# A change to a kernel

A Trainium2 kernel in Tile for eight cores. Each change is traced through the code before it is run; then its result is given, and at the end why.

## The inputs

From the reference program:

~~~python
kernel_name = 'mk_prb_d1_jaxref_r4_2d5e0e'
~~~

The reference program's inputs, by name, type and shape, before any split over the cores:

~~~text
L0_attn_x: bfloat16 [2, 2048, 512]
L0_attn_Wq: bfloat16 [16, 32, 32]
L0_attn_Wdkv: bfloat16 [16, 128, 32]
L0_attn_Wuk: bfloat16 [16, 128, 32]
L0_attn_Wuv: bfloat16 [16, 128, 32]
L0_attn_ln_g: bfloat16 [16, 128]
L0_attn_ln_b: bfloat16 [16, 128]
L0_attn_Wo_h: bfloat16 [16, 32, 32]
L0_attn_Wo: bfloat16 [512, 512]
L0_attn_bo: bfloat16 [512]
L0_ffn_gate_w: bfloat16 [512, 8]
L0_ffn_gate_b: bfloat16 [8]
L0_ffn_expert_w: bfloat16 [8, 512, 512]
L0_ffn_expert_b: bfloat16 [8, 512]
~~~

## The kernel

This version passes the check below. Lines that stand in the diff are not repeated here, as marked.

~~~python
import math
import concourse.bass as bass
from concourse import mybir
F32 = mybir.dt.float32
BF = mybir.dt.bfloat16
AF = mybir.ActivationFunctionType
ALU = mybir.AluOpType
AX = mybir.AxisListType
ET = mybir.EngineType
RG = [list(range(8))]
EPS = 1e-5
def input_shard_spec():
    hd = ("core_a", "core_b")
    return {
        "L0_attn_x": ("hbm", None, None),
        "L0_attn_Wq": (hd, None, None),
        "L0_attn_Wdkv": (hd, None, None),
        "L0_attn_Wuk": (hd, None, None),
        "L0_attn_Wuv": (hd, None, None),
        "L0_attn_ln_g": (hd, None),
        "L0_attn_ln_b": (hd, None),
        "L0_attn_Wo_h": (hd, None, None),
    }
def kernel(tc, ins, outs):
    from contextlib import ExitStack
    with ExitStack() as ctx:
        _body(ctx, tc, ins, outs)
def _body(ctx, tc, ins, outs):
    nc = tc.nc
    x = ins["L0_attn_x"]
    out = outs[0]
    const = ctx.enter_context(tc.sbuf_pool(name="const", bufs=1))
    work = ctx.enter_context(tc.sbuf_pool(name="work", bufs=3))
    pp = ctx.enter_context(tc.sbuf_pool(name="pp", bufs=8))
# ... lines 35 to 40 stand in the diff
        (eng or nc.sync).dma_start(
            out=xb[c][:, n0:n1, :],
            in_=x[0, 512 * c + 128 * n0 : 512 * c + 128 * n1, :].rearrange("(n p) d -> p n d", p=128),
        )
    def wload(name, pat, shape, eng=None):
        t = const.tile(shape, BF, name=name)
        (eng or nc.sync).dma_start(out=t[:], in_=pat)
        return t
    load_xb(0, nc.sync, 0, 2)
    load_xb(0, nc.scalar, 2, 4)
    wd = wload("wd", ins["L0_attn_Wdkv"][:, :, :].rearrange("h l d -> l h d"), [128, 4, 32])
    g4 = wload("g4", ins["L0_attn_ln_g"][:, :], [4, 128])
    wuk = wload("wuk", ins["L0_attn_Wuk"][:, :, :].rearrange("h l d -> l h d"), [128, 4, 32])
    wq = wload("wq", ins["L0_attn_Wq"][:, :, :].rearrange("h i j -> (h i) j"), [128, 32])
    wuv = wload("wuv", ins["L0_attn_Wuv"][:, :, :].rearrange("h l d -> l h d"), [128, 4, 32], nc.scalar)
    woh = wload("woh", ins["L0_attn_Wo_h"][:, :, :].rearrange("h i j -> (h i) j"), [128, 32], nc.scalar)
    b4 = wload("b4", ins["L0_attn_ln_b"][:, :], [4, 128], nc.scalar)
    load_xb(1)
    gw = wload("gw", ins["L0_ffn_gate_w"][:, :].rearrange("(k p) e -> p k e", p=128), [128, 4, 8])
    gb = wload("gb", ins["L0_ffn_gate_b"][:].partition_broadcast(128), [128, 8])
    we = [None] * 8
    be = [None] * 8
    ew = ins["L0_ffn_expert_w"]
    def load_we(e):
        we[e] = wload(f"we{e}", ew[e, :, :].rearrange("(k p) o -> p k o", p=128), [128, 4, 512])
        be[e] = wload(f"be{e}", ins["L0_ffn_expert_b"][e, :].partition_broadcast(128), [128, 512])
    load_we(0)
    bo = wload("bo", ins["L0_attn_bo"][:].partition_broadcast(128), [128, 512])
    load_we(1)
    load_we(2)
    load_xb(2)
    load_we(3)
    wo = wload("wo", ins["L0_attn_Wo"][:, :].rearrange("(n p) f -> p n f", p=128), [128, 4, 512])
    load_we(4)
    load_we(5)
# ... lines 76 to 84 stand in the diff
        out=ident[:], in_=ident[:], compare_op=ALU.not_equal, fill=1.0, base=0,
        pattern=[[-1, 128]], channel_multiplier=1,
# ... lines 87 to 94 stand in the diff
    nc.vector.memset(bm4[:], 0.0)
    for h in range(4):
        nc.vector.memset(bm[32 * h : 32 * h + 32, 32 * h : 32 * h + 32], 1.0)
# ... lines 98 to 108 stand in the diff
    xn = const.tile([128, 16, 128], BF, name="xn")
    kk = const.tile([128, 16, 4, 32], BF, name="kk")
    pr = const.tile([128, 2048], BF, name="pr")
    snd = [const.tile([128, 8, 128], BF, name=f"snd{e}") for e in range(4)]
# ... lines 113 to 122 stand in the diff
        nc.vector.bn_aggr(mv[:, n, :], st[:])
    def st_rsq(n0, n1):
        nc.scalar.activation(rl[:, n0:n1], mv[:, n0:n1, 1], AF.Ln, bias=epst[:])
        nc.scalar.activation(rr[:, n0:n1], rl[:, n0:n1], AF.Exp, scale=-0.5)
    def st_xn(n0, n1):
        for n in range(n0, n1):
            nc.vector.tensor_scalar(
                xn[:, n, :], xb[n // 4][:, n % 4, bass.ds(gsel * 128, 128)], mv[:, n, 0:1], rr[:, n : n + 1],
                ALU.subtract, ALU.mult,
            )
    def st_B(n0, n1, bank, cp=None):
# ... lines 134 to 150 stand in the diff
        for n in range(n0, n1):
            nc.tensor.matmul(
# ... lines 153 to 171 stand in the diff
        for n in range(n0, n1):
            nc.tensor.transpose(
# ... lines 174 to 180 stand in the diff
            nc.tensor.matmul(
# ... lines 182 to 252 stand in the diff
            q0 = 256 * u + (128 if (j == u and i == 1) else 0)
            n = 256 * (u + 1) - q0
            for h in range(4):
                hs = slice(32 * h, 32 * h + 32)
                nc.tensor.matmul(
                    (sa, sb)[h // 2][:, h % 2, 256 * i : 256 * i + n],
                    kT[hs, 128 * kt : 128 * kt + 128], qT[hs, q0 : q0 + n],
                    start=True, stop=True, tile_position=(32 * h, 0),
                )
    def exps(u, j, sa, sb):
        W = 512 if j < u else 384
        P = []
        for s_ in (sa, sb):
            t = pp.tile([128, 2, 512], BF, name="P", tag="P")
            nc.scalar.activation(t[:, :, 0:W], s_[:, :, 0:W], AF.Exp)
            if j == u:
                v = t[:].rearrange("p h (i c) -> p h i c", i=2)[:, :, :, 0:128]
                nc.gpsimd.affine_select(
                    out=v, in_=v, pattern=[[0, 2], [0, 2], [1, 128]], compare_op=ALU.is_ge, fill=0.0,
                    base=0, channel_multiplier=-1,
                )
            P.append(t)
        return P
    groups = [(u, j) for u in range(8) for j in [u] + list(range(u))]
    G = len(groups)
# ... lines 278 to 375 stand in the diff
    woT = const.tile([128, 4, 512], BF, name="woT")
    def prep_wo(k, bank):
# ... lines 378 to 402 stand in the diff
            for h in range(4):
                for qb in range(2):
                    if j == u and i == 1:
                        if qb == 0:
                            continue
                        c0 = 256
                    else:
                        c0 = 256 * i + 128 * qb
                    nc.tensor.matmul(
                        acc[:, qb, h, :], P_[h // 2][:, h % 2, c0 : c0 + 128], V[:, kt, h, :],
                        start=(first and i == 0 and h == 0 and qb == 0), stop=(j == u - 1 or u == 0),
                        skip_group_check=True,
                    )
# ... lines 416 to 422 stand in the diff
            o[:], av[:, :, 0:32], rd[:].unsqueeze(2).broadcast_to([128, 8, 32]), ALU.mult
        )
        fo[u] = o
    def finish_T(u, bank):
        t = bank.bitcast(BF)
        of = fo[u][:].rearrange("p (b h) e -> p b (h e)", b=2)
# ... lines 429 to 435 stand in the diff
    def exchange(e):
        with tc.collective(replica_groups=RG, shared_outs=[rcv[e][:]], sems=1) as cc:
            (sem,) = cc.sems
            inc = cc.remote_dma_broadcast_einops(
                rcv[e][:], snd[e][:].rearrange("p s q -> p (s q)"), remote_sem=sem,
                rearrange="R p (S q) -> S p R q",
            )
            cc.wait_inc(sem, inc, acquire=[rcv[e][:]])
    def outproj(e, bank):
        rv = rcv[e][:].rearrange("p (g b) q -> p g b q", b=2)
        for g in range(4):
            nc.tensor.matmul(
# ... lines 448 to 454 stand in the diff
            inc = cc.remote_dma_broadcast_einops(
                evr[e][:], res[e][:], remote_sem=sem, repeat="R p f -> S p R f"
            )
            cc.wait_inc(sem, inc, acquire=[evr[e][:]])
        for b in range(2):
            nc.sync.dma_start(
# ... lines 461 to 507 stand in the diff
    for u in range(7):
# ... lines 509 to 559 stand in the diff
~~~

## The check

Each version is built for the chip and then run in the instruction-level simulator with its race detector on. The run must end, and the outputs must be finite and agree with the reference within bounds. A version can fail by a data race, a semaphore race, a deadlock, NaN or inf, wrong values, a read of memory that it has not written, or a refusal by the build. The simulator fills memory that was never written with NaN and refuses most reads of bytes that still belong to an earlier tile. Tile gives a tile its slot at its first write; tiles of one tag take their slots in the order in which the code first writes them, while other ready work may be reordered; a deadlock over slots is found when the kernel is built. The race detector takes semaphore waits and drains, with what follows from them, as order. Queue order serves between TensorE's matmuls and transposes, except in the row-tile case below; on another engine it does not order a compute instruction's write after an earlier compute instruction's read, whatever the distance. It also counts as data races, when nothing orders them, two engines on one PSUM bank and 32-partition quadrant, reads included; two matmuls from different row tiles of one tiling mode into one bank and quadrant; and two Pool instructions in which different Q7 cores both read or both write the same 16 partitions, the cores being counted from each operand's start partition. A wait on an engine's compute instruction covers its earlier compute instructions. Most reads of SBUF or PSUM bytes last written under another tensor's name are refused, padding included.

## Change 1, to the kernel above

~~~diff
--- before.py
+++ after.py
@@ -35,6 +35,9 @@
     ps_sc = ctx.enter_context(tc.psum_pool(name="ps_sc", bufs=3))
     ps_acc = ctx.enter_context(tc.psum_pool(name="ps_acc", bufs=1))
     ps_f = ctx.enter_context(tc.psum_pool(name="ps_f", bufs=1))
+    pid = nc.partition_id()
+    bsel = pid % 2
+    gsel = pid // 2
     nc.scalar.preload_act_table_set("natural_log_exp_and_others")
     xb = [const.tile([128, 4, 512], BF, name=f"xb{c}") for c in range(4)]
     def load_xb(c, eng=None, n0=0, n1=4):
@@ -76,9 +79,7 @@
     load_we(6)
     load_we(7)
     load_xb(3)
-    pid = nc.partition_id()
-    bsel = pid % 2
-    gsel = pid // 2
+    ctx.enter_context(tc.manual_schedule(engines={ET.PE, ET.Activation, ET.DVE, ET.Pool}))
     ident = const.tile([128, 128], BF, name="ident")
     nc.gpsimd.memset(ident[:], 0.0)
     nc.gpsimd.affine_select(
@@ -87,8 +88,6 @@
     )
     epst = const.tile([128, 1], F32, name="epst")
     nc.vector.memset(epst[:], EPS)
-    cen = const.tile([128, 128], BF, name="cen")
-    nc.vector.tensor_scalar(cen[:], ident[:], 1.0, -1.0 / 128, ALU.mult, ALU.add)
     bm = const.tile([128, 128], BF, name="bm")
     nc.vector.memset(bm[:], 0.0)
     bm4 = const.tile([128, 4], BF, name="bm4")
@@ -98,11 +97,12 @@
         nc.vector.memset(bm4[32 * h : 32 * h + 32, h : h + 1], 1.0)
     ones = const.tile([128, 128], BF, name="ones")
     nc.vector.memset(ones[:], 1.0)
+    cen = const.tile([128, 128], BF, name="cen")
+    nc.vector.tensor_scalar(cen[:], ident[:], 1.0, -1.0 / 128, ALU.mult, ALU.add)
     xnT = const.tile([128, 2048], BF, name="xnT")
     kT = const.tile([128, 2048], BF, name="kT")
     qT = const.tile([128, 2048], BF, name="qT")
     V = const.tile([128, 16, 4, 33], BF, name="V")
-    nc.gpsimd.memset(V[:, :, :, 32:33], 1.0)
     mv = const.tile([128, 16, 2], F32, name="mv")
     rr = const.tile([128, 16], F32, name="rr")
     rl = const.tile([128, 16], F32, name="rl")
@@ -113,10 +113,14 @@
     rcv = [const.tile([128, 8, 128], BF, name=f"rcv{e}") for e in range(4)]
     res = [const.tile([128, 512], BF, name=f"res{e}") for e in range(4)]
     evr = [const.tile([128, 8, 512], BF, name=f"evr{e}") for e in range(4)]
-    for e in range(4):
-        nc.gpsimd.memset(snd[e][:], 0.0)
     def scratch():
         return ps_sc.tile([128, 2, 512], F32, name="sc", tag="sc")
+    def sF():
+        return ps_f.tile([128, 512], F32, name="ft", tag="ft")[:]
+    def sA():
+        return ps_acc.tile([128, 512], F32, name="acc", tag="acc")[:]
+    def sS():
+        return scratch()[:, 0, :]
     def st_stats(n):
         st = work.tile([128, 6], F32, name="st")
         nc.vector.bn_stats(st[:], xb[n // 4][:, n % 4, :])
@@ -134,17 +138,17 @@
         t = bank.bitcast(BF)
         for n in range(n0, n1):
             nc.tensor.transpose(t[:, 128 * (n - n0) : 128 * (n - n0) + 128], xn[:, n, :], ident[:])
-        (cp or nc.vector.tensor_copy)(xnT[:, 128 * n0 : 128 * n1], t[:, 0 : 128 * (n1 - n0)])
+        return lambda: (cp or nc.vector.tensor_copy)(xnT[:, 128 * n0 : 128 * n1], t[:, 0 : 128 * (n1 - n0)])
     def st_C1(n0, n1, bank):
         cs = slice(128 * n0, 128 * n1)
         t = bank[:, 0 : 128 * (n1 - n0)]
         nc.tensor.matmul(t, Gb[:], xnT[:, cs], start=True, stop=True)
-        nc.vector.tensor_tensor(pr[:, cs], t, xnT[:, cs], ALU.mult)
+        return lambda: nc.vector.tensor_tensor(pr[:, cs], t, xnT[:, cs], ALU.mult)
     def st_C2(n0, n1, bank, cp=None):
         cs = slice(128 * n0, 128 * n1)
         t = bank[:, 0 : 128 * (n1 - n0)]
         nc.tensor.matmul(t, Qb[:], xnT[:, cs], start=True, stop=True)
-        (cp or nc.vector.tensor_copy)(qT[:, cs], t)
+        return lambda: (cp or nc.vector.tensor_copy)(qT[:, cs], t)
     vcs = {}
     def st_D(n0, n1, bank):
         m = 4 * (n1 - n0)
@@ -153,19 +157,25 @@
                 bank[:, 4 * (n - n0) : 4 * (n - n0) + 4], pr[:, 128 * n : 128 * n + 128], bm4[:],
                 start=True, stop=True,
             )
-        vc = work.tile([128, 16], F32, name="vc")
-        nc.vector.tensor_scalar(vc[:, 0:m], bank[:, 0:m], 0.0, EPS, ALU.max, ALU.add)
-        vcs[n0] = vc
-    def st_rk(n0, n1, eng=None):
+        def post():
+            vc = work.tile([128, 16], F32, name="vc")
+            nc.vector.tensor_scalar(vc[:, 0:m], bank[:, 0:m], 0.0, EPS, ALU.max, ALU.add)
+            vcs[n0] = vc
+        return post
+    rks = {}
+    def st_rk(n0, n1):
         m = 4 * (n1 - n0)
         vl = work.tile([128, 16], F32, name="vl")
         rk = work.tile([128, 16], F32, name="rk")
         nc.scalar.activation(vl[:, 0:m], vcs[n0][:, 0:m], AF.Ln)
         nc.scalar.activation(rk[:, 0:m], vl[:, 0:m], AF.Exp, scale=-0.5)
-        (eng or nc.gpsimd).tensor_tensor(
+        rks[n0] = rk
+    def st_kk(n0, n1, eng):
+        m = 4 * (n1 - n0)
+        eng.tensor_tensor(
             kk[:, n0:n1, :, :].rearrange("p n h d -> p (n h) d"),
             xn[:, n0:n1, :].rearrange("p n (h d) -> p (n h) d", h=4),
-            rk[:, 0:m].unsqueeze(2).broadcast_to([128, m, 32]), ALU.mult,
+            rks[n0][:, 0:m].unsqueeze(2).broadcast_to([128, m, 32]), ALU.mult,
         )
     def st_E(n0, n1, bank, cp=None):
         t = bank.bitcast(BF)
@@ -174,7 +184,7 @@
                 t[:, 128 * (n - n0) : 128 * (n - n0) + 128],
                 kk[:, n, :, :].rearrange("p h d -> p (h d)"), ident[:],
             )
-        (cp or nc.vector.tensor_copy)(kT[:, 128 * n0 : 128 * n1], t[:, 0 : 128 * (n1 - n0)])
+        return lambda: (cp or nc.vector.tensor_copy)(kT[:, 128 * n0 : 128 * n1], t[:, 0 : 128 * (n1 - n0)])
     def st_F(n0, n1, bank):
         m = n1 - n0
         for n in range(n0, n1):
@@ -182,71 +192,12 @@
                 bank[:, 128 * (n - n0) : 128 * (n - n0) + 128], kT[:, 128 * n : 128 * n + 128], Nb[:],
                 start=True, stop=True,
             )
-        nc.vector.tensor_tensor(
+        return lambda: nc.vector.tensor_tensor(
             V[:, n0:n1, :, 0:32],
             bank[:, 0 : 128 * m].rearrange("p (n h e) -> p n h e", n=m, h=4),
             cv[:].rearrange("p (h e) -> p h e", h=4).unsqueeze(1).broadcast_to([128, m, 4, 32]),
             ALU.add,
         )
-    for n in (0, 1):
-        st_stats(n)
-    st_rsq(0, 2)
-    st_xn(0, 2)
-    p = scratch()
-    nc.tensor.matmul(p[:, 0, 0:128], cen[:], wd[:].rearrange("p h d -> p (h d)"), start=True, stop=True)
-    wc = const.tile([128, 128], BF, name="wc")
-    nc.scalar.copy(wc[:], p[:, 0, 0:128])
-    p2 = scratch()
-    nc.tensor.matmul(p2[:, 0, 0:4], g4[:], ident[0:4, 0:4], start=True, stop=True)
-    nc.tensor.matmul(p2[:, 0, 4:8], b4[:], ident[0:4, 0:4], start=True, stop=True)
-    gbT = const.tile([128, 8], BF, name="gbT")
-    nc.scalar.copy(gbT[:], p2[:, 0, 0:8])
-    def masked(lhsT, rhs, name, scale=1.0):
-        q = scratch()
-        nc.tensor.matmul(q[:, 0, 0:128], lhsT, rhs, start=True, stop=True)
-        t = const.tile([128, 128], BF, name=name)
-        nc.vector.scalar_tensor_tensor(t[:], q[:, 0, 0:128], scale, bm[:], ALU.mult, ALU.mult)
-        return t
-    Gb = masked(wc[:], wc[:], "Gb", 1.0 / 128)
-    wcg = const.tile([128, 4, 32], BF, name="wcg")
-    nc.vector.tensor_tensor(
-        wcg[:], wc[:].rearrange("p (h d) -> p h d", h=4),
-        gbT[:, 0:4].unsqueeze(2).broadcast_to([128, 4, 32]), ALU.mult,
-    )
-    wcgf = wcg[:].rearrange("p h d -> p (h d)")
-    def blk(src, name):
-        t = const.tile([128, 4, 32], BF, name=name)
-        nc.gpsimd.tensor_tensor(
-            t[:], src[:].unsqueeze(1).broadcast_to([128, 4, 32]),
-            bm[:].rearrange("p (h d) -> p h d", h=4), ALU.mult,
-        )
-        return t[:].rearrange("p h d -> p (h d)")
-    wq_b = blk(wq, "wq_b")
-    woh_b = blk(woh, "woh_b")
-    def transp(src, name):
-        q = scratch()
-        qb = q[:, 0, :].bitcast(BF)
-        nc.tensor.transpose(qb[:, 0:128], src, ident[:])
-        t = const.tile([128, 128], BF, name=name)
-        nc.scalar.copy(t[:], qb[:, 0:128])
-        return t
-    s = scratch()
-    st_B(0, 2, s[:, 0, :])
-    wqT = transp(wq_b, "wqT")
-    T1 = masked(wuk[:].rearrange("p h d -> p (h d)"), wcgf, "T1")
-    s = scratch()
-    st_C1(0, 2, s[:, 0, :])
-    q = scratch()
-    nc.tensor.matmul(q[:, 0, 0:128], wqT[:], T1[:], start=True, stop=True)
-    Qb = const.tile([128, 128], BF, name="Qb")
-    nc.scalar.mul(Qb[:], q[:, 0, 0:128], 1.0 / math.sqrt(128.0))
-    s = scratch()
-    st_D(0, 2, s[:, 0, :])
-    st_rk(0, 2, nc.vector)
-    s = scratch()
-    st_C2(0, 2, s[:, 0, :], nc.scalar.copy)
-    s = scratch()
-    st_E(0, 2, s[:, 0, :])
     def scores(u, j, sa, sb):
         for i in range(2):
             kt = 2 * j + i
@@ -278,98 +229,64 @@
     SA = {}
     SB = {}
     P = {}
-    SA[0] = scratch()
-    SB[0] = scratch()
-    scores(*groups[0], SA[0], SB[0])
-    P[0] = exps(*groups[0], SA[0], SB[0])
-    for n in (2, 3):
-        st_stats(n)
-    st_rsq(2, 4)
-    st_xn(2, 4)
-    s = scratch()
-    st_B(2, 4, s[:, 0, :])
-    s = scratch()
-    st_C1(2, 4, s[:, 0, :])
-    st_C2(2, 4, s[:, 1, :])
-    s = scratch()
-    st_D(2, 4, s[:, 0, :])
-    st_rk(2, 4, nc.vector)
-    s = scratch()
-    st_E(2, 4, s[:, 0, :])
-    T2 = masked(wuv[:].rearrange("p h d -> p (h d)"), wcgf, "T2")
-    wohT = transp(woh_b, "wohT")
-    q = scratch()
-    nc.tensor.matmul(q[:, 0, 0:128], T2[:], wohT[:], start=True, stop=True)
-    Nb = const.tile([128, 128], BF, name="Nb")
-    nc.vector.tensor_copy(Nb[:], q[:, 0, 0:128])
-    q = scratch()
-    nc.tensor.matmul(q[:, 0, 0:4], wuv[:].rearrange("p h d -> p (h d)"), gbT[:, 4:8], start=True, stop=True)
-    bws = const.tile([128, 4], F32, name="bws")
-    nc.vector.tensor_tensor(bws[:], q[:, 0, 0:4], bm4[:], ALU.mult)
-    bw1 = const.tile([128, 1], F32, name="bw1")
-    nc.vector.reduce_sum(bw1[:], bws[:], axis=AX.X)
-    bwb = const.tile([128, 128], BF, name="bwb")
-    nc.vector.tensor_scalar(bwb[:], ones[:], bw1[:], None, ALU.mult)
-    q = scratch()
-    nc.tensor.matmul(q[:, 0, 0:128], bwb[:], wohT[:], start=True, stop=True)
-    cv = const.tile([128, 128], F32, name="cv")
-    nc.vector.tensor_copy(cv[:], q[:, 0, 0:128])
-    s = scratch()
-    st_F(0, 4, s[:, 0, :])
     own = {}
     S8 = const.tile([128, 8], F32, name="S8")
     def gate_sum(bank):
         for k in range(4):
             nc.tensor.matmul(bank[:, 0:8], ones[:], gw[:, k, :], start=(k == 0), stop=(k == 3))
-        nc.vector.tensor_copy(S8[:], bank[:, 0:8])
-    def own_dve(c):
+        return lambda: nc.vector.tensor_copy(S8[:], bank[:, 0:8])
+    def own_x(c):
+        xo = const.tile([128, 512], BF, name=f"xo{c}")
+        nc.vector.tensor_copy(xo[:], xb[c][:, bass.ds(gsel, 1), :].rearrange("p n d -> p (n d)"))
+        acc = const.tile([128, 512], F32, name=f"facc{c}")
+        nc.gpsimd.tensor_tensor(acc[:], xo[:], bo[:], ALU.add)
+        own[c] = dict(xo=xo, acc=acc)
+    def own_n(c):
         mo = const.tile([128, 2], F32, name=f"mo{c}")
         nc.vector.tensor_copy(mo[:, 0:1], mv[:, 4 * c : 4 * c + 4, 0][:, bass.ds(gsel, 1)])
         nc.vector.tensor_copy(mo[:, 1:2], rr[:, 4 * c : 4 * c + 4][:, bass.ds(gsel, 1)])
-        xo = const.tile([128, 512], BF, name=f"xo{c}")
-        nc.vector.tensor_copy(xo[:], xb[c][:, bass.ds(gsel, 1), :].rearrange("p n d -> p (n d)"))
         xno = const.tile([128, 512], BF, name=f"xno{c}")
-        nc.vector.tensor_scalar(xno[:], xo[:], mo[:, 0:1], mo[:, 1:2], ALU.subtract, ALU.mult)
-        acc = const.tile([128, 512], F32, name=f"facc{c}")
-        nc.gpsimd.tensor_tensor(acc[:], xo[:], bo[:], ALU.add)
-        own[c] = dict(mo=mo, xo=xo, xno=xno, acc=acc)
-    def own_T(c, key, bank):
+        nc.vector.tensor_scalar(xno[:], own[c]["xo"][:], mo[:, 0:1], mo[:, 1:2], ALU.subtract, ALU.mult)
+        own[c].update(mo=mo, xno=xno)
+    def own_T(c, key, bank, cp=None):
         t = bank.bitcast(BF)
         for k in range(4):
             nc.tensor.transpose(t[:, 128 * k : 128 * k + 128], own[c][key][:, 128 * k : 128 * k + 128], ident[:])
         d = const.tile([128, 512], BF, name=f"{key}T{c}")
-        nc.vector.tensor_copy(d[:], t[:, 0:512])
         own[c][key + "T"] = d
+        return lambda: (cp or nc.vector.tensor_copy)(d[:], t[:, 0:512])
     def own_gate(c, bank):
         rT, mo = own[c]["xoT"], own[c]["mo"]
         for k in range(4):
             nc.tensor.matmul(
                 bank[:, 0:8], rT[:, 128 * k : 128 * k + 128], gw[:, k, :], start=(k == 0), stop=(k == 3)
             )
-        lg = work.tile([128, 8], F32, name="lg")
-        nc.vector.scalar_tensor_tensor(lg[:], S8[:], mo[:, 0:1], bank[:, 0:8], ALU.mult, ALU.subtract)
-        nr = work.tile([128, 1], F32, name="nr")
-        nc.vector.tensor_scalar(nr[:], mo[:, 1:2], -1.0, None, ALU.mult)
-        lg2 = work.tile([128, 8], F32, name="lg2")
-        nc.vector.scalar_tensor_tensor(lg2[:], lg[:], nr[:], gb[:], ALU.mult, ALU.add)
-        m8 = work.tile([128, 8], F32, name="m8")
-        nc.vector.max(m8[:], lg2[:])
-        w = const.tile([128, 8], F32, name=f"w{c}")
-        nc.vector.tensor_scalar(w[:], lg2[:], m8[:, 1:2], 0.5, ALU.is_ge, ALU.mult)
-        own[c]["w"] = w
+        def post():
+            lg = work.tile([128, 8], F32, name="lg")
+            nc.vector.scalar_tensor_tensor(lg[:], S8[:], mo[:, 0:1], bank[:, 0:8], ALU.mult, ALU.subtract)
+            nr = work.tile([128, 1], F32, name="nr")
+            nc.vector.tensor_scalar(nr[:], mo[:, 1:2], -1.0, None, ALU.mult)
+            lg2 = work.tile([128, 8], F32, name="lg2")
+            nc.vector.scalar_tensor_tensor(lg2[:], lg[:], nr[:], gb[:], ALU.mult, ALU.add)
+            m8 = work.tile([128, 8], F32, name="m8")
+            nc.vector.max(m8[:], lg2[:])
+            w = const.tile([128, 8], F32, name=f"w{c}")
+            nc.vector.tensor_scalar(w[:], lg2[:], m8[:, 1:2], 0.5, ALU.is_ge, ALU.mult)
+            own[c]["w"] = w
+        return post
     ft = {}
     def ffn_mm(c, e, ks):
         if 0 in ks:
-            ft[(c, e)] = ps_f.tile([128, 512], F32, name="ft", tag="ft")
+            ft[(c, e)] = sF()
         t = ft[(c, e)]
         xT = own[c]["xnoT"]
         for k in ks:
-            nc.tensor.matmul(t[:], xT[:, 128 * k : 128 * k + 128], we[e][:, k, :], start=(k == 0), stop=(k == 3))
+            nc.tensor.matmul(t, xT[:, 128 * k : 128 * k + 128], we[e][:, k, :], start=(k == 0), stop=(k == 3))
     def ffn_post(c, e):
-        t = ft[(c, e)]
+        t = ft.pop((c, e))
         acc = own[c]["acc"]
         z = work.tile([128, 512], BF, name="z")
-        nc.vector.tensor_tensor(z[:], t[:], be[e][:], ALU.add)
+        nc.vector.tensor_tensor(z[:], t, be[e][:], ALU.add)
         y = work.tile([128, 512], BF, name="y")
         nc.vector.tensor_scalar(y[:], z[:], 0.0, own[c]["w"][:, e : e + 1], ALU.max, ALU.mult)
         nc.gpsimd.tensor_tensor(acc[:], acc[:], y[:], ALU.add)
@@ -378,25 +295,7 @@
         t = bank.bitcast(BF)
         for n in range(4):
             nc.tensor.transpose(t[:, 128 * n : 128 * n + 128], wo[:, n, 128 * k : 128 * k + 128], ident[:])
-        nc.vector.tensor_copy(woT[:, k, :], t[:, 0:512])
-    for n in range(4, 8):
-        st_stats(n)
-    st_rsq(4, 8)
-    st_xn(4, 8)
-    s = scratch()
-    st_B(4, 8, s[:, 0, :])
-    s = scratch()
-    st_C1(4, 8, s[:, 0, :])
-    st_C2(4, 8, s[:, 1, :])
-    s = scratch()
-    st_D(4, 8, s[:, 0, :])
-    own_dve(0)
-    s = scratch()
-    own_T(0, "xno", s[:, 0, :])
-    own_T(0, "xo", s[:, 1, :])
-    s = scratch()
-    gate_sum(s[:, 0, :])
-    own_gate(0, s[:, 1, :])
+        return lambda: nc.vector.tensor_copy(woT[:, k, :], t[:, 0:512])
     def pv(u, j, P_, acc, first):
         for i in range(2):
             kt = 2 * j + i
@@ -416,7 +315,7 @@
     fo = {}
     def finish_dve(u, acc):
         rd = work.tile([128, 8], F32, name="rd")
-        av = acc[:].rearrange("p b h e -> p (b h) e")
+        av = acc.rearrange("p b h e -> p (b h) e")
         nc.vector.reciprocal(rd[:], av[:, :, 32])
         o = work.tile([128, 8, 32], BF, name="o")
         nc.vector.tensor_tensor(
@@ -429,7 +328,7 @@
         for b in range(2):
             nc.tensor.transpose(t[:, 128 * b : 128 * b + 128], of[:, b, :], ident[:])
         h = 2 * (u % 2)
-        nc.vector.tensor_copy(
+        return lambda: nc.vector.tensor_copy(
             snd[u // 2][:].rearrange("p (g b) q -> p g b q", b=2)[:, h : h + 2, bass.ds(bsel, 1), :],
             t[:, 0:256].rearrange("p (g b q) -> p g b q", g=2, b=1),
         )
@@ -448,7 +347,7 @@
                 bank, rv[:, g, bass.ds(bsel, 1), :].rearrange("p b q -> p (b q)"), woT[:, g, :],
                 start=(g == 0), stop=(g == 3),
             )
-        nc.vector.tensor_tensor(res[e][:], bank, own[e]["acc"][:], ALU.add)
+        return lambda: nc.vector.tensor_tensor(res[e][:], bank, own[e]["acc"][:], ALU.add)
     def gather(e):
         with tc.collective(replica_groups=RG, shared_outs=[evr[e][:]], sems=1) as cc:
             (sem,) = cc.sems
@@ -461,47 +360,167 @@
                 out=out[b, 512 * e : 512 * e + 512, :].rearrange("(g q) d -> q g d", q=128),
                 in_=evr[e][:].rearrange("p (g b) d -> p g b d", b=2)[:, :, b, :],
             )
+    nc.gpsimd.memset(V[:, :, :, 32:33], 1.0)
+    for n in (0, 1):
+        st_stats(n)
+    st_rsq(0, 2)
+    st_stats(2)
+    p = sF()
+    nc.tensor.matmul(p[:, 0:128], cen[:], wd[:].rearrange("p h d -> p (h d)"), start=True, stop=True)
+    wc = const.tile([128, 128], BF, name="wc")
+    nc.scalar.copy(wc[:], p[:, 0:128])
+    p2 = sA()
+    nc.tensor.matmul(p2[:, 0:4], g4[:], ident[0:4, 0:4], start=True, stop=True)
+    gbT = const.tile([128, 8], BF, name="gbT")
+    nc.scalar.copy(gbT[:, 0:4], p2[:, 0:4])
+    st_xn(0, 2)
+    def masked(bank, lhsT, rhs, name, scale=1.0):
+        nc.tensor.matmul(bank[:, 0:128], lhsT, rhs, start=True, stop=True)
+        t = const.tile([128, 128], BF, name=name)
+        nc.vector.scalar_tensor_tensor(t[:], bank[:, 0:128], scale, bm[:], ALU.mult, ALU.mult)
+        return t
+    def blk(src, name):
+        t = const.tile([128, 4, 32], BF, name=name)
+        nc.gpsimd.tensor_tensor(
+            t[:], src[:].unsqueeze(1).broadcast_to([128, 4, 32]),
+            bm[:].rearrange("p (h d) -> p h d", h=4), ALU.mult,
+        )
+        return t[:].rearrange("p h d -> p (h d)")
+    def transp(bank, src, name):
+        qb = bank.bitcast(BF)
+        nc.tensor.transpose(qb[:, 0:128], src, ident[:])
+        t = const.tile([128, 128], BF, name=name)
+        nc.scalar.copy(t[:], qb[:, 0:128])
+        return t
+    wq_b = blk(wq, "wq_b")
+    woh_b = blk(woh, "woh_b")
+    for e in range(4):
+        nc.gpsimd.memset(snd[e][:], 0.0)
+    b = st_B(0, 2, sS(), nc.scalar.copy)
+    Gb = masked(sS(), wc[:], wc[:], "Gb", 1.0 / 128)
+    wcg = const.tile([128, 4, 32], BF, name="wcg")
+    nc.vector.tensor_tensor(
+        wcg[:], wc[:].rearrange("p (h d) -> p h d", h=4),
+        gbT[:, 0:4].unsqueeze(2).broadcast_to([128, 4, 32]), ALU.mult,
+    )
+    wcgf = wcg[:].rearrange("p h d -> p (h d)")
+    b()
+    wqT = transp(sS(), wq_b, "wqT")
+    b = st_C1(0, 2, sF())
+    T1 = masked(sA(), wuk[:].rearrange("p h d -> p (h d)"), wcgf, "T1")
+    b()
+    q = sS()
+    nc.tensor.matmul(q[:, 0:128], wqT[:], T1[:], start=True, stop=True)
+    Qb = const.tile([128, 128], BF, name="Qb")
+    nc.scalar.mul(Qb[:], q[:, 0:128], 1.0 / math.sqrt(128.0))
+    b = st_D(0, 2, sS())
+    b()
+    st_rk(0, 2)
+    b = st_C2(0, 2, sS(), nc.scalar.copy)
+    b()
+    st_stats(3)
+    st_kk(0, 2, nc.vector)
+    st_rsq(2, 4)
+    b = st_E(0, 2, sF())
+    b()
+    st_xn(2, 4)
+    SA[0] = scratch()
+    SB[0] = scratch()
+    scores(*groups[0], SA[0], SB[0])
+    P[0] = exps(*groups[0], SA[0], SB[0])
+    b = st_B(2, 4, sA())
+    b()
+    T2 = masked(sF(), wuv[:].rearrange("p h d -> p (h d)"), wcgf, "T2")
+    b = st_C1(2, 4, sS())
+    b()
+    b = st_C2(2, 4, sA())
+    b()
+    b = st_D(2, 4, sF())
+    b()
+    st_rk(2, 4)
+    st_stats(4)
+    st_kk(2, 4, nc.vector)
+    wohT = transp(sS(), woh_b, "wohT")
+    b = st_E(2, 4, sA())
+    b()
+    q = sF()
+    nc.tensor.matmul(q[:, 0:128], T2[:], wohT[:], start=True, stop=True)
+    nc.tensor.matmul(q[:, 128:132], b4[:], ident[0:4, 0:4], start=True, stop=True)
+    Nb = const.tile([128, 128], BF, name="Nb")
+    nc.vector.tensor_copy(Nb[:], q[:, 0:128])
+    nc.vector.tensor_copy(gbT[:, 4:8], q[:, 128:132])
+    st_stats(5)
+    q = sA()
+    nc.tensor.matmul(q[:, 0:4], wuv[:].rearrange("p h d -> p (h d)"), gbT[:, 4:8], start=True, stop=True)
+    bws = const.tile([128, 4], F32, name="bws")
+    nc.vector.tensor_tensor(bws[:], q[:, 0:4], bm4[:], ALU.mult)
+    bw1 = const.tile([128, 1], F32, name="bw1")
+    nc.vector.reduce_sum(bw1[:], bws[:], axis=AX.X)
+    bwb = const.tile([128, 128], BF, name="bwb")
+    nc.vector.tensor_scalar(bwb[:], ones[:], bw1[:], None, ALU.mult)
+    q = sF()
+    nc.tensor.matmul(q[:, 0:128], bwb[:], wohT[:], start=True, stop=True)
+    cv = const.tile([128, 128], F32, name="cv")
+    nc.vector.tensor_copy(cv[:], q[:, 0:128])
+    st_stats(6)
+    st_stats(7)
+    st_rsq(4, 8)
+    own_x(0)
+    own_n(0)
+    b = st_F(0, 4, sA())
+    b()
+    st_xn(4, 8)
+    b = st_B(4, 8, sF())
+    b()
     ex = {g: [] for g in range(G + 2)}
+    pre = {g: [] for g in range(G + 2)}
     dv = {g: [] for g in range(G + 2)}
     ac = {g: [] for g in range(G + 2)}
-    pre = {g: [] for g in range(G + 2)}
     po = {g: [] for g in range(G + 2)}
-    ac[0] += [lambda: st_rk(4, 8, nc.vector)]
-    ex[1] += [lambda k: st_E(4, 8, k)]
-    ex[2] += [lambda k: st_F(4, 8, k)]
-    dv[2] += [lambda: own_dve(1)]
-    ex[3] += [lambda k: own_T(1, "xno", k), lambda k: own_T(1, "xo", k)]
-    ex[4] += [lambda k: own_gate(1, k)]
+    ex[-1] = [lambda k: st_C1(4, 8, k), lambda k: st_C2(4, 8, k)]
+    ex[0] += [lambda k: st_D(4, 8, k), gate_sum]
+    ac[0] += [lambda: st_rk(4, 8)]
+    pre[1] += [lambda: st_kk(4, 8, nc.vector)]
+    ex[1] += [lambda k: st_E(4, 8, k), lambda k: own_T(0, "xno", k)]
+    ex[2] += [lambda k: own_T(0, "xo", k)]
+    ex[3] += [lambda k: st_F(4, 8, k), lambda k: own_gate(0, k)]
     for i, n in enumerate(range(8, 12)):
         dv[i] += [lambda n=n: st_stats(n)]
-    ac[4] += [lambda: st_rsq(8, 12)]
-    pre[4] += [lambda: st_xn(8, 12)]
+    ac[3] += [lambda: st_rsq(8, 12)]
+    pre[5] += [lambda: st_xn(8, 12)]
     ex[5] += [lambda k: st_B(8, 12, k)]
-    ex[6] += [lambda k: st_C1(8, 12, k)]
-    ex[6] += [lambda k: st_C2(8, 12, k)]
+    ex[6] += [lambda k: st_C1(8, 12, k), lambda k: st_C2(8, 12, k)]
+    ex[7] += [lambda k: st_D(8, 12, k)]
+    ac[7] += [lambda: st_rk(8, 12)]
+    pre[8] += [lambda: st_kk(8, 12, nc.vector)]
     ex[8] += [lambda k: st_E(8, 12, k)]
-    ex[7] += [lambda k: st_D(8, 12, k)]
-    ac[8] += [lambda: st_rk(8, 12, nc.vector)]
     ex[9] += [lambda k: st_F(8, 12, k)]
+    dv[5] += [lambda: own_x(1)]
+    dv[6] += [lambda: own_n(1)]
+    ex[8] += [lambda k: own_T(1, "xno", k)]
+    ex[9] += [lambda k: own_T(1, "xo", k)]
+    ex[10] += [lambda k: own_gate(1, k)]
     for k_ in range(4):
-        ex[(8, 9, 10, 10)[k_]] += [lambda k, k_=k_: prep_wo(k_, k)]
+        ex[(10, 11, 12, 12)[k_]] += [lambda k, k_=k_: prep_wo(k_, k)]
     for i, n in enumerate(range(12, 16)):
-        dv[8 + i] += [lambda n=n: st_stats(n)]
+        dv[9 + i] += [lambda n=n: st_stats(n)]
     ac[12] += [lambda: st_rsq(12, 16)]
-    pre[12] += [lambda: st_xn(12, 16)]
-    ex[13] += [lambda k: st_B(12, 16, k)]
-    ex[14] += [lambda k: st_C1(12, 16, k), lambda k: st_C2(12, 16, k)]
-    ex[15] += [lambda k: st_D(12, 16, k)]
-    ac[16] += [lambda: st_rk(12, 16, nc.vector)]
-    ex[16] += [lambda k: st_E(12, 16, k)]
-    ex[17] += [lambda k: st_F(12, 16, k)]
-    dv[10] += [lambda: own_dve(2)]
-    ex[12] += [lambda k: own_T(2, "xno", k)]
-    ex[13] += [lambda k: own_T(2, "xo", k)]
-    ex[15] += [lambda k: own_gate(2, k)]
-    dv[18] += [lambda: own_dve(3)]
-    ex[19] += [lambda k: own_T(3, "xno", k), lambda k: own_T(3, "xo", k)]
-    ex[20] += [lambda k: own_gate(3, k)]
+    pre[14] += [lambda: st_xn(12, 16)]
+    ex[14] += [lambda k: st_B(12, 16, k)]
+    ex[15] += [lambda k: st_C1(12, 16, k), lambda k: st_C2(12, 16, k)]
+    ex[16] += [lambda k: st_D(12, 16, k)]
+    ac[16] += [lambda: st_rk(12, 16)]
+    pre[18] += [lambda: st_kk(12, 16, nc.gpsimd)]
+    ex[19] += [lambda k: st_E(12, 16, k)]
+    ex[20] += [lambda k: st_F(12, 16, k)]
+    dv[13] += [lambda: own_x(2)]
+    dv[14] += [lambda: own_n(2)]
+    ex[17] += [lambda k: own_T(2, "xno", k), lambda k: own_T(2, "xo", k)]
+    ex[18] += [lambda k: own_gate(2, k)]
+    dv[20] += [lambda: own_x(3)]
+    dv[21] += [lambda: own_n(3)]
+    ex[23] += [lambda k: own_T(3, "xno", k), lambda k: own_T(3, "xo", k)]
+    ex[24] += [lambda k: own_gate(3, k)]
     ends = {}
     for g, (u, j) in enumerate(groups):
         ends[u] = g
@@ -509,51 +528,52 @@
         ex[ends[u] + 2] = [lambda k, u=u: finish_T(u, k)] + ex[ends[u] + 2]
         if u % 2 == 1:
             po[ends[u] + 2] += [lambda u=u: exchange(u // 2)]
-    for e, s_ in ((0, 11), (1, 18), (2, 26)):
+    for e, s_ in ((0, 13), (1, 21), (2, 30)):
         ex[s_] += [lambda k, e=e: outproj(e, k)]
         po[s_] += [lambda e=e: gather(e)]
+    F0 = 3
     blocks = [(c, e) for c in range(4) for e in range(8)]
     acc = {}
     def do_pv(g):
         u, j = groups[g]
         first = j == u
         if first:
-            acc[u] = ps_acc.tile([128, 2, 4, 33], F32, name="acc", tag="acc")
+            acc[u] = sA()[:, 0:264].rearrange("p (b h e) -> p b h e", b=2, h=4)
         pv(u, j, P.pop(g), acc[u], first)
         if g == ends[u]:
             finish_dve(u, acc[u])
-    with tc.manual_schedule(engines={ET.PE, ET.Activation, ET.DVE, ET.Pool}):
-        SA[1] = scratch()
-        for g in range(G):
-            if g + 1 < G:
-                SB[g + 1] = scratch()
-                scores(*groups[g + 1], SA[g + 1], SB[g + 1])
-                P[g + 1] = exps(*groups[g + 1], SA[g + 1], SB[g + 1])
-            for f in ac[g] + pre[g]:
-                f()
-            if g >= 1:
-                do_pv(g - 1)
-            blkc = blocks[g] if g < len(blocks) else None
-            if blkc:
-                ffn_mm(*blkc, (0, 1))
-            if g + 2 < G:
-                SA[g + 2] = scratch()
-            assert len(ex[g]) <= 2, (g, len(ex[g]))
-            if ex[g]:
-                x_ = SA[g + 2] if g + 2 < G else scratch()
-                for i, f in enumerate(ex[g]):
-                    f(x_[:, i, :])
-            if blkc:
-                ffn_mm(*blkc, (2, 3))
-                ffn_post(*blkc)
-            for f in dv[g]:
-                f()
-            for f in po[g]:
-                f()
-        do_pv(G - 1)
-        x_ = scratch()
-        finish_T(7, x_[:, 0, :])
-        exchange(3)
-        x_ = scratch()
-        outproj(3, x_[:, 0, :])
-        gather(3)
+    def extras(g, x_):
+        assert len(ex[g]) <= 2, (g, len(ex[g]))
+        posts = [f(x_[:, i, :]) for i, f in enumerate(ex[g])]
+        for f in posts:
+            f()
+    SA[1] = scratch()
+    extras(-1, SA[1])
+    for g in range(G):
+        if g + 1 < G:
+            SB[g + 1] = scratch()
+            scores(*groups[g + 1], SA[g + 1], SB[g + 1])
+            P[g + 1] = exps(*groups[g + 1], SA[g + 1], SB[g + 1])
+        for f in pre[g]:
+            f()
+        if g >= 1:
+            do_pv(g - 1)
+        blkc = blocks[g - F0] if 0 <= g - F0 < len(blocks) else None
+        if blkc:
+            ffn_mm(*blkc, (0, 1))
+        if g + 2 < G:
+            SA[g + 2] = scratch()
+        if ex[g]:
+            extras(g, SA[g + 2] if g + 2 < G else scratch())
+        if blkc:
+            ffn_mm(*blkc, (2, 3))
+            ffn_post(*blkc)
+        for f in dv[g] + ac[g] + po[g]:
+            f()
+    do_pv(G - 1)
+    x_ = scratch()
+    finish_T(7, x_[:, 0, :])()
+    exchange(3)
+    x_ = scratch()
+    outproj(3, x_[:, 0, :])()
+    gather(3)
~~~

### Trace

1. The hunks in order.
 - `pid`, `bsel`, `gsel` move ahead of the loads. `tc.manual_schedule` now starts before `ident`.
 - `cen` moves after `ones`, and the V-column and `snd` memsets move later.
 - New `sF` (tag ft, 1 bank), `sA` (tag acc, 1 bank) and `sS` (half of a 2-bank "sc" tile).
 - `st_B/C1/C2/D/E/F`, `gate_sum`, `own_T`, `own_gate`, `prep_wo`, `finish_T` and `outproj` return their evacuation as a closure.
 - `st_rk` splits into `st_rk` and `st_kk`; `own_dve` splits into `own_x` and `own_n`.
 - The preamble is re-interleaved. `b4`'s transpose moves into columns 128:132 of the `q` bank.
 - The ex/pre/dv/ac/po tables are retimed, FFN starts at `F0 = 3`, `acc[u]` is a 264-column view of `sA()`, and `extras` runs all PE parts before the posts.

2. PSUM space. ps_sc is 3 x 2 banks, ps_acc 1, ps_f 1: 8 banks. `[128, 512]` F32 is 2048 bytes, exactly one bank; 2*4*33 = 264 columns fit. The SBUF tiles keep their names and shapes, so there is no growth to add up.

3. Does an in-order schedule deadlock on the one-slot tags? It does not if each tile's last access precedes the next tile's first write in code order.
 - ft: `p` (read by the `wc` copy), C1(0,2) (its `b()` comes before E), E(0,2), T2, D(2,4), q for Nb, q for cv, B(4,8). Each is evacuated before the next `sF()` is written.
 - acc: `p2`, T1, B(2,4), C2(2,4), E(2,4), q for bws, F(0,4), then `acc[0]`. The same holds.
 - C1(0,2) and T1 are open together, but in different tags; DVE does T1's operation, then `pr`. No cycle.

4. Tag sc, three slots. Before the scores: B(0,2), Gb, wqT, q, D and C2; at most two are open. Then SA[0] and SB[0], both read by exps(0) before C1(2,4) takes `sS()`. In the loop, g=0 writes SB[1] with SA[1] live, then SA[2]: three. At g=1 SB[2] needs a slot that exps(1) frees, and exps(1) precedes it in code on ACT, waiting only for scores(1). At g=34 no SA is made, and `ex[34]`, `ex[35]` are empty. The tail tiles go one after another.

5. Deferred posts: is anything read before its closure is called? In the preamble B(0,2)'s `b()` precedes C1; C1's `b()` precedes D; D's precedes `st_rk`, which needs `vcs[0]`; C2's and E's precede scores(0). For chunk 2:4 the order B, C1, C2, D, rk, kk, E has a `b()` each time. Nb and cv are written before F(0,4). B(4,8)'s `b()` precedes `extras(-1)`. Within one `extras` call, no pair has a PE part reading its partner's post: D(4,8) with `gate_sum`, E with `own_T`, F with `own_gate(0)`. Clean.

6. Timing of the chunks. Groups of u start at 0,1,3,6,10,15,21,28; ends are 0,2,5,9,14,20,27,35; G=36.
 - 4:8: `ex[-1]` gives qT, D at 0, `ac[0]` rk, `pre[1]` kk, E at 1. Scores for group 3 (kt 4,5) are issued at g=2. F at 3, while pv(3) runs at g=4.
 - 8:12: stats at 0..3. Does `ac[3]` see stats(11)? `dv[g] + ac[g]` puts dv first, yes. xn at 5, B 5, C 6, D 7, rk 7, kk 8, E 8; scores(10) at g=9. F 9; pv(10) at g=11.
 - 12:16: stats 9..12, rsq 12, xn 14, B 14, C 15, D 16, rk 16, kk 18 on Pool with SBUF operands only, E 19; scores(21) at g=20. F 20; pv(21) at g=22.
 - `rks` tiles have three buffers, and each is read before another three are written.

7. FFN. Block (0,0) is at g=3: xnoT0 from `ex[1]`, xoT0 from `ex[2]`, and the gate post in `ex[3]` sets `w` before `ffn_post`. c=1 starts at g=11 (gate at 10), c=2 at 19 (gate 18), c=3 at 27 (gate 24). The last block is at g=34. `own_n(3)` at 21 reads mv/rr written at 12. Outproj 0,1,2 at 13,21,30 follow the end of c=0,1,2 at g=10,18,26 and the exchanges at 4,11,22. woT is complete at 12.

8. The assert of two extras. finish_T lands on 2,4,7,11,16,22,29. The counts are: 2 has finish_T and xo; 7 has finish_T and D; 11 has finish_T and prep; 16 has finish_T and D; 12 and 17 have two each. None reaches three. finish_T(u) at ends+2 reads `fo[u]`, set at ends+1.

9. The `q` bank: a full-array matmul, then `b4` with 4 rows, both `start=True` in one bank with no wait. Does the second destroy the first? The Trainium skill's PSUM page says the start flag clears bits, not data, and the first group is already complete. Is it a row-tile conflict? A 128-row matmul is not another row tile of the 4-row matmul's tiling mode, so the counted case does not arise. DVE does both reads, after the writes. gbT 0:4 comes from ACT and 4:8 from DVE, each before its reader.

10. `acc[u]` reuses a bank other matmuls marked. pv's first matmul has `start` at i=0,h=0,qb=0 and covers 128 partitions, so, as that page says, the whole bank's bits clear and the other columns overwrite. For j == u, W=384 reads columns 0:256 and 256:384, all written by scores.

11. Banks against engines: PE writes bank 0 and bank 1 of `x_`, then DVE reads; later scores rewrite them after those reads. Each is an access to the same tile, ordered by the generated semaphores. Within one `scores` call `(sa, sb)[h // 2]` and h%2 put the four heads in different banks, so its row tiles do not share one. Pool operands start at partition 0 throughout.

12. Moved initialisations: the V ones column precedes pv(0). `snd` memsets precede finish_T(0) at g=2. `cen` follows `ident` and precedes its matmul. `bm` is written before `blk` and `masked`. Every new closure name (Gb, Qb, Nb, cv, bsel) is bound before its first call.

13. Collectives keep their form and now come at po[4], 11, 13, 21, 22, 30 and the tail, in the same order on all cores. Which engine waits inside them is not printed; program order gives no cycle visible here.

14. Nothing found fails. The riskiest new access is the shared `q` bank with `b4`'s start flag, closed by both groups being finished and by `nc.vector.tensor_copy(Nb[:], q[:, 0:128])` coming after both. The next is the deferred posts, closed by `for f in posts: f()` inside each `extras`. The forecast is a pass.

Verdict before the run: it passes the check (chance of passing: 87 in 100).

### Result

The version passed the check.

## Why change 1 passed

A near version read memory that it had not written, or went out of bounds:

~~~text
concourse.bass_interp.WorkerFailure: Worker process crashed during simulation: 3 (exit code 1), 8 (exit code 1)
Worker 3 raised RuntimeError: Attempt to read data for sbuf tensor woT_235 (id: 70) accessed memory that's uninitialized
(The other workers' errors are in this exception's `raised`, and on stderr.)
~~~

From that version to this one:

~~~diff
--- before.py
+++ after.py
@@ -502,5 +502,5 @@
     ex[10] += [lambda k: own_gate(1, k)]
     for k_ in range(4):
-        ex[(10, 12, 12, 13)[k_]] += [lambda k, k_=k_: prep_wo(k_, k)]
+        ex[(10, 11, 12, 12)[k_]] += [lambda k, k_=k_: prep_wo(k_, k)]
     for i, n in enumerate(range(12, 16)):
         dv[9 + i] += [lambda n=n: st_stats(n)]
~~~

A tight place is `woT`. `outproj` reads all four slices, `woT[:, g, :]`, and is first called from `ex[13]`. `prep_wo` now returns its copy as a closure. `extras` builds `posts`, running every PE part in the list, before `for f in posts: f()` runs the first copy. A slice used at 13 must therefore be prepared at 12 or earlier. The tuple `(10, 11, 12, 12)` does that. `ex[11]` holds `finish_T(3)` and `prep_wo(1)`, and `ex[12]` holds `prep_wo(2)` and `prep_wo(3)`, so the two-entry assert also holds.

The near version used `(10, 12, 12, 13)`. Its `ex[13]` was `prep_wo(3)` followed by `outproj(0)`. The transposes ran, then the outproj matmuls, and only then the copy into `woT[:, 3, :]`. Being first in the list did not help. The message names `woT_235` as uninitialized. By the code it is slice 3, since the copies of slices 0, 1 and 2 are issued by the end of group 12.

The deciding rule is how Tile tracks dependencies as the code is traced: Python order fixes which write a read can depend on, so a read traced before the first write has nothing to wait for. The message confirms the unwritten read. The kernel before the change had no such gap, because its `prep_wo` issued the copy immediately.

On a chip. No chip run of this version is shown, and a pass in the simulator leaves that open.

The trace in hindsight. Step 7 decided it with "woT is complete at 12" and outproj 0 at 13; the recount agrees. Step 5 asked the right question about partners within one `extras` call, but named only three pairs and never joined it to `woT`. Step 14 ranked the shared `q` bank as riskiest and left out the one-group margin on `woT`, where the near version broke. Its second choice, the deferred posts, was the right area, but `for f in posts: f()` protects only later calls, not a partner in the same call. Step 9's dismissal of a row-tile conflict rested on the rule that the check states. Step 13 rested partly on unprinted waiting behaviour; the run found no deadlock there.

To carry over. When evacuations become closures run after all matmuls of a batch, check that every tile a batch's matmuls read was copied in an earlier batch, since an earlier position in the same list no longer suffices.
